# A change to a kernel

A Trainium2 kernel in raw Bass for eight cores. Each change is traced through the code before it is run; then its result is given, and at the end why.

## The inputs

The reference program's inputs, by name, type and shape, before any split over the cores:

~~~text
x: float32 [8, 64, 256]
ctx_768: float32 [8, 1601, 192]
L0_xattn_Wq: float32 [256, 1024]
L0_xattn_Wk: float32 [192, 1024]
L0_xattn_Wv: float32 [192, 1024]
L0_xattn_Wo: float32 [1024, 256]
L0_xattn_bo: float32 [256]
L0_attn_norm_w: float32 [256]
L0_attn_x_proj_w: float32 [144, 256]
L0_attn_dt_proj_w: float32 [256, 16]
L0_attn_dt_proj_b: float32 [256]
L0_attn_A_log: float32 [256, 64]
L0_attn_D: float32 [256]
L0_attn_out_proj_w: float32 [256, 256]
L0_ffn_weight: float32 [256, 256]
L0_ffn_bias: float32 [256]
~~~

## The kernel

This version passes the check below. Parts that the changes do not touch are left out, as marked.

~~~python
from contextlib import ExitStack
import numpy as np
import concourse.bass as bass
import concourse.mybir as mybir
F32 = mybir.dt.float32
F32R = mybir.dt.float32r
I32 = mybir.dt.int32
ALU = mybir.AluOpType
ACT = mybir.ActivationFunctionType
AX = mybir.AxisListType
P = 128
NCORES = 8
NQ, DM = 64, 256
NK, DC = 1601, 192
HEADS, DH = 16, 64
INNER = HEADS * DH
PAIRS = INNER // P
# ... lines 18 to 22 left out
KT = -(-NK // P)
KLAST = NK - (KT - 1) * P
NKP = NK + NK % 2
NG = 4
GROUPS = [(-(-KT * g // NG), -(-KT * (g + 1) // NG) - -(-KT * g // NG)) for g in range(NG)]
CHUNKS = [(k * P, min(n * P, NK - k * P)) for k, n in GROUPS]
RH, RW = DC + 2, 2 * DC + 2
PARTS = [(0, 32), (32, 32)]
NP = len(PARTS)
LAST = NP - 1
TILES = HEADS * NQ // P
TILE_PART = [p for p, (_, n) in enumerate(PARTS) for _ in range(HEADS * n // P)]
FIRST_TILE = [HEADS * q0 // P for q0, _ in PARTS]
LAST_TILE = [HEADS * (q0 + n) // P - 1 for q0, n in PARTS]
HEADS_IN = [P // n for _, n in PARTS]
RUNS = []
for part, (_, tokens_in) in enumerate(PARTS):
    if RUNS and RUNS[-1][2] == tokens_in:
        RUNS[-1] = (RUNS[-1][0], RUNS[-1][1] + 1, tokens_in)
    else:
        RUNS.append((part, 1, tokens_in))
# ... lines 44 to 48 left out
QGROUPS = HEADS // 4
EARLY_Q = -(-HEADS_IN[0] // 4)
Q_BATCHES = [(0, EARLY_Q), (EARLY_Q, EARLY_Q + 1), (EARLY_Q + 1, QGROUPS)]
WARM_UP = 11
PT_BUFS = 4
def tile_groups_needed(t):
    p = TILE_PART[t]
    return -(-HEADS_IN[p] * (t - FIRST_TILE[p] + 1) // 4)
SLOTS = TILES + 3
# ... lines 58 to 68 stand in the diff
        at = {"project": [0], "rsqrt": [0], "rs": [1], "dt_bias": [2], "softplus": [2], "dt": [3], "rows": [3],
              "dta": [4, 4, 5, 6, 7, 8, 0, 0], "dtx": [4],
              "u": [4, 4, 5, 7, 7, 8, 9, 9],
              "decay": [4, 5, 6, 7, 8, 9, 0, 0],
              "scan": [5, 6, 7, 8, 9, 10, 11, 12],
              "gate": [6, 7, 10, 11, 12, 13, 12, 13],
# ... lines 75 to 81 stand in the diff
REDUCE_ON_DVE = [[i for i in order if p == LAST and i in (6, 7)] for p, order in enumerate(REDUCE_ORDER)]
# ... lines 83 to 89 stand in the diff
def misc_turns():
# ... lines 91 to 102 stand in the diff
        for p, name, _ in at_step(step):
            if name == "project" and p < LAST:
                turns.append((name, p))
    return turns
MISC_TURNS = misc_turns()
def dta_on_act(p, i):
    return p == LAST and i in (6, 7)
def dta_on_dve(p, i):
    return p == LAST and i == 0
# ... lines 112 to 120 stand in the diff
def key_rows(kt):
    return P if kt < KT - 1 else KLAST
def build_program():
    nc = bass.Bass("TRN2", target_bir_lowering=False)
    def din(name, shape):
        return nc.dram_tensor(name, shape, F32, kind="ExternalInput").ap()
    x_d = din("x", [NQ, DM])
    ctx_d, ctxT_d = din("ctx", [NK, DC]), din("ctxT", [P + 2 * DT, NK])
    wq_d, wk_d = din("wq", [QGROUPS, P, 2, 256]), din("wk", [QGROUPS, P, 2, 256])
    wv_d, wo_d = din("wv", [DC, INNER]), din("wo", [P, PAIRS, DM])
    bo_d, fb_d = din("bo", [DM]), din("ffn_b", [DM])
    cols_d, negA_d = din("cols", [P, 6]), din("a_log", [P, 2, STATE])
    xp_dt_d, xpT_d = din("xp_dt", [RANK, DM]), din("xpT", [P, 2, 2 * STATE])
    dtwT_d, opT_d, fw_d = din("dtwT", [RANK, DM]), din("opT", [P, 2, DM]), din("ffn_w", [P, 2, DM])
    out_d = nc.dram_tensor("out", [NQ, DM], F32, kind="ExternalOutput").ap()
    bc_scratch = nc.dram_tensor("bc_scratch", [P * NQ], F32, kind="Internal").ap()
    es = ExitStack()
    def sb(name, shape, dt=F32):
        return es.enter_context(nc.sbuf_tensor(name, shape, dt))
    def sem(name):
        return es.enter_context(nc.semaphore(name))
# ... lines 142 to 145 left out
    wo, wo_sum, wo_mean = sb("wo_s", [P, PAIRS, DM]), sb("wo_sum", [P, PAIRS]), sb("wo_mean", [P, PAIRS])
    opT, opc, op_mean = sb("opT_s", [P, 2, DM]), sb("op_centered", [P, 2, DM]), sb("op_mean", [P, 2])
    xpT, WdtT, wdT = (sb(n, s) for n, s in (("xpT_s", [P, 2, 2 * STATE]), ("WdtT", [P, 2, DM]), ("wdT", [P, 2, DM])))
    negA, cols = sb("negA", [P, 2, STATE]), sb("cols_s", [P, 6])
    norm_c, dtb_c, D_c = cols[:, 0:2], cols[:, 2:4], cols[:, 4:6]
    bias_r, bo_r = sb("bias_r", [NQ, DM]), sb("bo_r", [NQ, DM])
    fw = sb("fw", [P, 2 * DM])
    fw_scale, fw_inv = sb("fw_scale", [P, 2 * DM // FP6_BLOCK]), sb("fw_inv", [P, 2 * DM // FP6_BLOCK])
    x0, xT0 = sb("x0", [NQ, DM]), sb("xT0", [P, 2, NQ])
    xb, xbT = sb("xb", [NQ, DM]), sb("xbT", [P, 2, NQ])
# ... lines 156 to 159 left out
    rows = sb("rows", [P, KT, RW], F32R)
    cmax, nmax = sb("cmax", [P, 2, NG]), sb("nmax", [P, 2])
    prob = sb("prob", [P, NK])
    ptH = [sb(f"ptH{i}", [P, 4, P], F32R) for i in range(PT_BUFS)]
    ptL = [sb(f"ptL{i}", [P, 4, P], F32R) for i in range(PT_BUFS)]
    oraw = sb("oraw", [P, RW])
    rinv, olow, osb = sb("rinv", [P, 1]), sb("olow", [P, DC]), sb("osb", [P, DC])
    oT = sb("oT", [P, 2, P])
    ao = sb("ao", [P, PAIRS, NQ])
# ... lines 169 to 179 left out
    dtx = [sb("dtx" + i, [P, 2, n]) for i, n in per_part]
    wsq = [sb("wsq" + i, [P, n]) for i, n in per_part]
    dsum = sb("dsum", [P, 2, PARTS[LAST][1]])
# ... lines 183 to 186 left out
    decay_buf = [sb(f"decay{k}", [P, swords[k]]) for k in range(2)]
# ... lines 188 to 194 left out
    bcr = [(ct[:].bitcast(F32) if p == LAST else bcr_buf)[:, 0:2 * STATE * n].rearrange("p (w s q) -> p w s q", w=2, s=STATE)
           for p, (_, n) in enumerate(PARTS)]
    HW = DM // 2
# ... lines 198 to 210 left out
    qd = bcr_buf[:, KT * DC:KT * DC + INNER].rearrange("p (m c) -> p m c", m=PAIRS)
    xp_dt, dtwT = (bcr_buf[0:RANK, KT * DC + INNER + DM * k:KT * DC + INNER + DM * k + DM] for k in range(2))
    fw_tmp = [decay_buf[1][:, 2048 + 2 * DM * i:2048 + 2 * DM * (i + 1)] for i in range(4)]
    bank = [es.enter_context(nc.psum_tensor(f"bank{i}", [P, 512], F32)) for i in range(8)]
    o_bank, misc = bank[6], bank[7]
    Q_BANK, QP_BANK = [bank[4], bank[5], bank[4]], [bank[6 + j % 2] for j in range(QGROUPS)]
    bc_ps = [(bank[0] if p == LAST else misc)[:, 0:n] for p, (_, n) in enumerate(PARTS)]
    z_ps = [(bank[1] if p == LAST else misc)[:, n:3 * n].rearrange("p (h q) -> p h q", h=2) for p, (_, n) in enumerate(PARTS)]
    ms_ps = [(bank[7] if p == LAST else misc)[:, 3 * n:4 * n] for p, (_, n) in enumerate(PARTS)]
    red_ps = [[bank[h + 2 * (p < LAST)][:, 0:256] for h in range(2)] for p in range(NP)]
    c_ps, out_ps, var_ps, fT_ps = bank[4], bank[5], bank[6], bank[2]
# ... lines 222 to 224 left out
    s_ct = [sem(f"ctx_columns_loaded{c}") for c in range(NG)]
    s_raw = [sem(f"ctx_rows_loaded{g}") for g in range(NG)]
# ... lines 227 to 237 left out
    s_wmean, s_woc, s_opc = sem("weight_means"), sem("wo_centered_ready"), sem("out_proj_centered_ready")
    s_xbc, s_xbt = sem("residual_centered"), sem("residual_transposed")
    s_scores, s_nmax, s_exp = sem("scores_summed"), sem("negmax"), sem("exp_done")
# ... lines 241 to 260 left out
    def wait(eng, s, value):
        if value > 0:
            eng.wait_ge(s, value)
# ... lines 264 to 268 left out
        def sync():
            eng.wait_ge(s, count[0])
# ... lines 271 to 274 left out
    def chunk(p, i):
        h, g = i % 2, i // 2
        return h, g, slice(g * NS[p], (g + 1) * NS[p])
    def tokens(p):
        return slice(PARTS[p][0], PARTS[p][0] + PARTS[p][1])
    def dta_done(p, i):
        if dta_on_dve(p, i):
            return s_dtaD, chunks_done(dta_on_dve, p, i, True)
        return s_dtaP, chunks_done(dta_on_pool, p, i, True)
    def u_done(p, i):
        on = u_on_dve(p, i)
        return (s_uD if on else s_uP), chunks_done(u_on_dve, p, i, on)
    def gate_done(p, i):
        on = gate_on_dve(p, i)
        return (s_gD if on else s_gP), chunks_done(gate_on_dve, p, i, on)
    def pt_of(t, g):
# ... lines 291 to 296 stand in the diff
    ACT_STATES = [act_states[2 * i:2 * i + 2] if i < 5 else act_states[10:] for i in range(6)]
    def decay_done(p, i):
        if dta_on_act(p, i):
            return s_dAx, act_states.index(NS[p] * i + NS[p] - 1) + 1
        return s_dA, sum(not dta_on_act(pp, ii) for pp in range(p + 1) for ii in range(NCH[pp] if pp < p else i + 1))
    def misc_turn(name, k):
        return MISC_TURNS.index((name, k))
    def qprime_columns(q, j, run):
        p0, count, n = run
# ... lines 306 to 314 left out
    def spread(v, p):
        return v.unsqueeze(1).broadcast_to([P, 2, PARTS[p][1]])
    QUANT_OPS = 13
    def quantize_op(eng, k, src, v, b, c2, d, scale, inv, out, factor=None):
        n = scale.shape[1]
        blocks = [P, n, FP6_BLOCK]
        c1 = out
        if k == 0:
            return eng.tensor_reduce(scale, by_block(src), AX.X, ALU.max, apply_absolute_value=True)
        if k == 1:
            return eng.tensor_scalar(scale, scale, 1.0 / FP6_MAX / 8, SCALE_FLOOR / 8, ALU.mult, ALU.max)
        if k == 2:
            return eng.reciprocal(inv, scale)
        if k == 3:
            return eng.tensor_tensor(by_block(v), by_block(src), inv.unsqueeze(2).broadcast_to(blocks), ALU.mult)
        if k == 4:
            return eng.tensor_tensor(b.bitcast(I32), v.bitcast(I32), exp_bits[:].broadcast_to([P, n * FP6_BLOCK]),
# ... lines 332 to 340 left out
        if k == 9:
            return eng.tensor_tensor(d, d, c1, ALU.subtract)
        if k == 10:
            return eng.tensor_tensor(b, b, c2, ALU.subtract)
        if k == 11:
            return eng.tensor_tensor(d, d, b, ALU.min)
        if factor is None:
            return eng.tensor_tensor(by_block(out), by_block(d), scale.unsqueeze(2).broadcast_to(blocks), ALU.mult)
        return eng.scalar_tensor_tensor(by_block(out), by_block(d), factor, scale.unsqueeze(2).broadcast_to(blocks),
                                        ALU.mult, ALU.mult)
    with es, nc.Block() as block:
        @block.sync
        def _(sp_):
# ... lines 354 to 361 left out
            def load_rows(g):
                k0, n = GROUPS[g]
                full = n if k0 + n < KT else n - 1
                src = ctx_d[k0 * P:(k0 + full) * P, :].rearrange("(k p) d -> p k d", k=full)
                sp_.dma_start(raw[:, k0:k0 + full, :], src).then_inc(s_raw[g], 16)
# ... lines 367 to 370 left out
            for c in range(NG):
# ... lines 372 to 374 left out
            for g in range(NG):
                load_rows(g)
            sp_.dma_start(wo[:], wo_d).then_inc(s_wo, 16)
# ... lines 378 to 386 left out
            for p, (q0, n) in enumerate(PARTS):
                sp_.wait_ge(s_bc, p + 1)
                mine = bc_scratch[P * q0:P * (q0 + n)]
                sp_.dma_start(mine.rearrange("(s q) -> s q", q=n), bc[p][:]).then_inc(s_bcst, 16)
                sp_.wait_ge(s_rowL, NG)
                sp_.wait_ge(s_qp, QGROUPS)
                sp_.wait_ge(s_wdt_mm, 1)
                if p == LAST:
                    sp_.wait_ge(s_scores, NG * TILES)
# ... lines 396 to 399 left out
                for w in range(2):
                    for k in range(BC_LOADS):
                        states = slice(STATE // BC_LOADS * k, STATE // BC_LOADS * (k + 1))
                        src = mine.rearrange("(w s q) -> w s q", w=2, q=n)[w, states]
# ... lines 404 to 408 left out
        def _(pool):
# ... lines 410 to 416 left out
            pool.memset(mean_mat[:], 1.0 / DM)
            pool.memset(exp_bits[:], 0x7F800000)
            pool.memset(rows[:, :, DC:DC + 1].bitcast(F32), 1.0)
            pool.memset(rows[:, :, DC + 1:RH].bitcast(F32), 0.0)
# ... lines 421 to 423 left out
            for c, (c0, n) in enumerate(CHUNKS):
                pool.wait_ge(s_ctTh, c + 1)
                low = ctT[DT:P, c0:c0 + n]
                pool.tensor_tensor(low, ctB[DT:P, c0:c0 + n], low.bitcast(F32), ALU.subtract).then_inc(s_ctT, 1)
            pool.wait_ge(s_ctT, NG)
            for g, (k0, n) in enumerate(GROUPS):
                pool.wait_ge(s_rowH, g + 1)
                full = n if k0 + n < KT else n - 1
                last = pool.tensor_tensor(rows[:, k0:k0 + full, RH:RW], raw[:, k0:k0 + full, :],
                                          rows[:, k0:k0 + full, 0:DC].bitcast(F32), ALU.subtract)
                if full < n:
                    link(last)
                    last = pool.tensor_tensor(rows[0:KLAST, KT - 1, RH:RW], raw[0:KLAST, KT - 1, :],
                                              rows[0:KLAST, KT - 1, 0:DC].bitcast(F32), ALU.subtract)
                last.then_inc(s_rowL, 1)
            pool.wait_ge(s_rowL, NG)
            pool.wait_ge(s_ident, 1)
# ... lines 441 to 449 stand in the diff
                rs0, rs1 = rs[p][:, 0, :], rs[p][:, 1, :]
                if name == "project":
# ... lines 452 to 457 stand in the diff
                    pool.memset(dA[p][:, :, :, 0], 0.0).then_inc(s_decay0, 1)
                    if p == 0:
                        pool.memset(hs[p][:, :, :, 0], 0.0).then_inc(s_carried, 1)
                if name == "project" and p < LAST:
                    pool.wait_ge(s_sq, p + 1)
                    pool.tensor_tensor(xw[p][:], rc[:, :, tokens(p)], norm_c[:].unsqueeze(2).broadcast_to([P, 2, n]), ALU.mult)
                    mark(pool.tensor_tensor(xD[p][:], rc[:, :, tokens(p)], D_c[:].unsqueeze(2).broadcast_to([P, 2, n]), ALU.mult))
                if name == "rs" and p < LAST:
# ... lines 466 to 471 left out
                if name == "dt_bias" and p < LAST:
                    pool.wait_ge(s_misc, misc_turn("project", p) + 1)
                    link(pool.tensor_tensor(zdt[p][:], zdt[p][:], spread(rs1, p), ALU.mult))
                    pool.tensor_tensor(zdt[p][:], zdt[p][:], dtb_c[:].unsqueeze(2).broadcast_to([P, 2, n]), ALU.add).then_inc(s_z[p], 1)
# ... lines 476 to 480 left out
                if name == "dt" and p < LAST:
# ... lines 482 to 486 left out
                if name == "dtx" and p < LAST:
                    sync()
                    pool.tensor_tensor(dtx[p][:], xw[p][:], dt_[p][:], ALU.mult).then_inc(s_dtx[p], 1)
                if name in ("dta", "u", "gate"):
                    h, g, s = chunk(p, i)
                if name == "dta" and dta_on_pool(p, i):
                    pool.tensor_tensor(dA[p][:, h, s, 1:], dt_[p][:, h, :].unsqueeze(1).broadcast_to([P, NS[p], n]),
                                       negA[:, h, s].unsqueeze(2).broadcast_to([P, NS[p], n]), ALU.mult).then_inc(s_dtaP, 1)
                if name == "u" and not u_on_dve(p, i):
                    pool.wait_ge(s_dtx[p], 1)
                    pool.wait_ge(s_bcr[p][0][g * BC_LOADS // SG[p]], 16)
                    pool.tensor_tensor(hs[p][:, h, s, 1:], dtx[p][:, h, :].unsqueeze(1).broadcast_to([P, NS[p], n]),
                                       bcr[p][:, 0, s, :], ALU.mult).then_inc(s_uP, 1)
                if name == "gate" and not gate_on_dve(p, i):
# ... lines 501 to 508 left out
        def _(act):
# ... lines 510 to 513 left out
            act.activation(x0guess[:], x0log[:], ACT.Exp, scale=-0.5).then_inc(s_guess, 1)
            act.wait_ge(s_x0T, 1)
            act.activation(xT0[:].rearrange("p h q -> p (h q)"), bank[5][:, 0:2 * NQ], ACT.Copy).then_inc(s_xT0, 1)
            def place_q(batch):
# ... lines 518 to 520 left out
                act.activation(qd[0:DH, 2 * j0:2 * j1, 0:NQ],
                               b[0:DH, 0:P * (j1 - j0)].rearrange("p (m q) -> p m q", q=NQ),
                               ACT.Copy, scale=DH ** -0.5).then_inc(s_qdA, j1 - j0)
            def qprime_high(j):
                act.wait_ge(s_qp, j + 1)
                for run in RUNS:
                    act.activation(qprime_columns(qpH, j, run), qprime_bank(j, run), ACT.Copy).then_inc(s_qpH, 1)
            def columns_tail(c):
                c0, n = CHUNKS[c]
                act.wait_ge(s_ct[c], 32)
                act.activation(ctT[:, c0:c0 + n], ctB[:, c0:c0 + n], ACT.Copy).then_inc(s_ctTh, 1)
            def rows_high(g):
                k0, n = GROUPS[g]
                full = n if k0 + n < KT else n - 1
                act.wait_ge(s_raw[g], 16 * (1 + (full < n)))
                last = act.activation(rows[:, k0:k0 + full, 0:DC], raw[:, k0:k0 + full, :], ACT.Copy)
                if full < n:
                    last = act.activation(rows[0:KLAST, KT - 1, 0:DC], raw[0:KLAST, KT - 1, :], ACT.Copy)
                last.then_inc(s_rowH, 1)
            def exp_of_chunk(t, c):
                c0, n = CHUNKS[c]
                act.wait_ge(s_nmax, t + 1)
                wait(act, s_pt, NG * (t - 1) + c + 1)
                act.activation(prob[:, c0:c0 + n], bank[c][:, 0:n], ACT.Exp,
                               bias=nmax[:, t % 2:t % 2 + 1]).then_inc(s_exp, 1)
            def high_of_group(t, g):
                k0, n = GROUPS[g]
                i = NG * t + g
                act.wait_ge(s_pt, i + 1)
                wait(act, s_pv, i + 1 - PT_BUFS)
                act.activation(ptH[i % PT_BUFS][:, 0:n, :], pt_of(t, g)[:, 0:n * P].rearrange("p (n q) -> p n q", n=n),
                               ACT.Copy).then_inc(s_ptH, 1)
            def copy_o(t):
                act.wait_ge(s_pv, NG * (t + 1))
                wait(act, s_o, t)
                act.activation(oraw[:], o_bank[:, 0:RW], ACT.Copy).then_inc(s_oraw, 1)
            def copy_oT(t):
                act.wait_ge(s_oT, t + 1)
                act.activation(oT[:, 0, :], oT_of(t)[:, 0:P], ACT.Copy)
                act.activation(oT[0:DT, 1, :], oT_of(t)[0:DT, P:2 * P], ACT.Copy).then_inc(
                    s_misc if t < TILES - 1 else s_last_oT, 1)
            def copy_ao(t):
                p = TILE_PART[t]
                m0 = (t - FIRST_TILE[p]) * HEADS_IN[p] // 2
                act.wait_ge(s_ao, t + 1)
                act.activation(ao[:, m0:m0 + HEADS_IN[p] // 2, tokens(p)],
                               ao_of(t)[:, 0:DH].rearrange("p (m q) -> p m q", q=PARTS[p][1]), ACT.Copy).then_inc(
                                   s_misc if t < TILES - 1 else s_last_ao, 1)
            def act_decays(batch):
                act.wait_ge(s_dt[LAST], 1)
                act.wait_ge(s_negA, 1)
                for k in ACT_STATES[batch]:
                    h, g, s = chunk(LAST, k // NS[LAST])
                    s0 = s.start + k % NS[LAST]
                    act.activation(dA[LAST][:, h, s0, 1:], dt_[LAST][:, h, :], ACT.Exp,
                                   scale=negA[:, h, s0:s0 + 1]).then_inc(s_dAx, 1)
            def tail(p, name, i):
                n = PARTS[p][1]
                if name == "rsqrt":
                    act.wait_ge(s_var, p + 1)
                    link(act.activation(rlog[:, :, 0:n], ve[:, :, 0:n], ACT.Ln))
                    act.activation(rguess[:, :, 0:n], rlog[:, :, 0:n], ACT.Exp, scale=-0.5).then_inc(s_rsq, 1)
                if name == "softplus":
                    act.wait_ge(s_z[p], 1)
                    if p < LAST:
                        link(act.activation(sp[p][:], zdt[p][:], ACT.Abs))
                        act.activation(dt_[p][:], zdt[p][:], ACT.Relu)
                        link(act.activation(sp[p][:], sp[p][:], ACT.Exp, scale=-1.0))
# ... lines 589 to 591 left out
                if name == "decay" and p > 0 and i == 0:
                    act.wait_ge(s_scan, CH0[p])
                    act.activation(hs[p][:, :, :, 0], hs[p - 1][:, :, :, PARTS[p - 1][1]], ACT.Copy).then_inc(s_carried, 1)
                if name == "decay" and p == LAST and i < len(ACT_STATES) - 1:
                    act_decays(i)
                if name == "decay" and not dta_on_act(p, i):
# ... lines 598 to 600 left out
                if name == "decay" and p == LAST and i == len(ACT_STATES) - 1:
                    act_decays(i)
                if name == "ffn_quant":
# ... lines 604 to 607 left out
                    act.activation(fguess[:], flog[:], ACT.Exp, scale=-0.5).then_inc(s_frsq, 1)
                if name == "ffn_transpose":
                    act.wait_ge(s_fT, 1)
                    act.activation(fqT[:].rearrange("p h q -> p (h q)"), fT_ps[:, 0:P], ACT.Copy).then_inc(s_fqT, 1)
            place_q(0)
            for c in range(NG):
                columns_tail(c)
            for j in range(EARLY_Q):
                qprime_high(j)
            place_q(1)
            for t in range(SLOTS):
                for c in range(NG):
# ... lines 620 to 627 stand in the diff
                        exp_of_chunk(t - 1, 3)
                    if 0 <= t - 2 < TILES - 1 and c == 1:
                        copy_o(t - 2)
                    if t == TILES and c == 2:
                        high_of_group(t - 1, 2)
# ... lines 633 to 638 stand in the diff
                        tail(p, name, i)
                    if t < TILES and c == 3:
                        exp_of_chunk(t, 0)
                    if t == 0 and c == 0:
                        qprime_high(EARLY_Q)
                    if t == 0 and 1 <= c <= 2:
                        rows_high(c - 1)
                    if t == 0 and c == NG - 1:
                        place_q(2)
# ... lines 648 to 651 left out
                    if step == WDT_STEP:
# ... lines 653 to 655 left out
                        act.wait_ge(s_wdt_mm, 1)
                        for k in range(2):
                            act.activation(xpT[:, k, :], xpT[:, k, :], ACT.Copy, scale=norm_c[:, k:k + 1])
                            last = act.activation(WdtT[:, k, :], misc[:, DM * k:DM * k + DM], ACT.Copy,
                                                  scale=norm_c[:, k:k + 1])
                        last.then_inc(s_misc, 1)
                    if step in WO_STEPS:
                        share = WO_STEPS.index(step)
                        each = PAIRS // len(WO_STEPS)
# ... lines 665 to 673 stand in the diff
                            act.activation(opc[:, k, :], opT[:, k, :], ACT.Copy, scale=1.0 / DM,
                                           accum_out=op_mean[:, k:k + 1]).then_inc(s_wmean, 1)
                    if step == XB_STEP:
                        act.wait_ge(s_xbt, 1)
                        act.activation(xbT[:].rearrange("p h q -> p (h q)"), misc[:, 0:2 * NQ], ACT.Copy).then_inc(s_misc, 1)
                    if step == FW_STEP:
                        act.wait_ge(s_fwT, 1)
                        act.activation(wdT[:].rearrange("p h d -> p (h d)"), misc[:], ACT.Copy).then_inc(s_misc, 1)
            for step in range(4 * SLOTS, LAST_STEP + 1):
# ... lines 683 to 685 left out
        def _(dve):
# ... lines 687 to 697 left out
            dve.tensor_scalar(x0[:], x0[:], mv[:, 0:1], x0rs[:], ALU.subtract, ALU.mult).then_inc(s_x0, 1)
# ... lines 699 to 705 left out
            def qprime_low(j):
                dve.wait_ge(s_qpH, (j + 1) * len(RUNS))
                for run in RUNS:
                    dve.tensor_tensor(qprime_columns(qpL, j, run), qprime_bank(j, run),
                                      qprime_columns(qpH, j, run).bitcast(F32), ALU.subtract).then_inc(s_qpL, 1)
            def columns(c):
# ... lines 712 to 715 left out
                dve.tensor_tensor(ctL[:, c0:c0 + n], ctA[:, c0:c0 + n], ctH[:, c0:c0 + n].bitcast(F32),
                                  ALU.subtract).then_inc(s_ctL, 1)
            def chunk_max(t, c):
                _, n = CHUNKS[c]
                dve.wait_ge(s_scores, NG * t + c + 1)
                ins = dve.tensor_reduce(cmax[:, t % 2, c:c + 1], bank[c][:, 0:n], AX.X, ALU.max)
                if c == NG - 1:
                    link(ins)
                    wait(dve, s_exp, NG * (t - 1))
                    dve.tensor_reduce(nmax[:, t % 2:t % 2 + 1], cmax[:, t % 2, :], AX.X, ALU.max,
                                      negate=True).then_inc(s_nmax, 1)
            def low_of_group(t, g):
                k0, n = GROUPS[g]
                i = NG * t + g
                dve.wait_ge(s_ptH, i + 1)
# ... lines 731 to 737 stand in the diff
                    else:
                        dve.wait_ge(s_pv, NG * (t + 1))
                    dve.reciprocal(rinv[:], o[:, DC:DC + 1]).then_inc(s_norm, 1)
                if k == 1:
                    dve.wait_ge(s_norm, 2 * t + 1)
                    dve.tensor_scalar(olow[:], o[:, RH:RW], rinv[:], None, ALU.mult).then_inc(s_norm, 1)
                if k == 2:
                    dve.wait_ge(s_norm, 2 * t + 2)
                    wait(dve, s_oT, t)
                    dve.scalar_tensor_tensor(osb[:], o[:, 0:DC], rinv[:], olow[:], ALU.mult, ALU.add).then_inc(s_o, 1)
            def add_out(t):
                p = TILE_PART[t]
                n, x = PARTS[p][1], rc[:, :, tokens(p)]
                if t == 0:
                    dve.wait_ge(s_misc, misc_turn("xb", 0) + 1)
                dve.wait_ge(s_op, t + 1)
                before = xbT[:, :, tokens(p)] if t == FIRST_TILE[p] else x
                dve.tensor_tensor(x, misc[:, 0:2 * n].rearrange("p (h q) -> p h q", h=2), before, ALU.add).then_inc(s_misc, 1)
                if t == LAST_TILE[p]:
                    dve.wait_ge(s_misc, misc_turn("out", t) + 1)
                    dve.tensor_tensor(sq[:, :, 0:n], x, x, ALU.mult).then_inc(s_sq, 1)
# ... lines 759 to 766 left out
            def tail(p, name, i):
# ... lines 768 to 771 left out
                if name == "project":
                    if p < LAST:
# ... lines 774 to 780 left out
                    if p < LAST:
                        dve.tensor_copy(zdt[p][:], z_ps[p]).then_inc(s_misc, 1)
                if name == "project" and p == LAST:
                    mark(dve.tensor_tensor(xw[p][:], x, norm_c[:].unsqueeze(2).broadcast_to([P, 2, n]), ALU.mult))
                    mark(dve.tensor_tensor(xD[p][:], x, D_c[:].unsqueeze(2).broadcast_to([P, 2, n]), ALU.mult))
                if name == "rs" and p == LAST:
# ... lines 787 to 789 left out
                if name == "dt_bias" and p == LAST:
# ... lines 791 to 794 left out
                    mark(dve.tensor_tensor(zdt[p][:], zdt[p][:], dtb_c[:].unsqueeze(2).broadcast_to([P, 2, n]), ALU.add))
# ... lines 796 to 799 left out
                if name == "dt" and p == LAST:
                    dve.wait_ge(s_sp, p + 1)
                    dve.scalar_tensor_tensor(dt_[p][:], zdt[p][:], 0.0, sp[p][:], ALU.max, ALU.add).then_inc(s_dt[p], 1)
                if name == "dtx" and p == LAST:
                    dve.wait_ge(s_dt[p], 1)
                    sync()
                    dve.tensor_tensor(dtx[p][:], xw[p][:], dt_[p][:], ALU.mult).then_inc(s_dtx[p], 1)
                if name in ("dta", "u", "scan", "gate"):
                    h, g, s = chunk(p, i)
                if name == "dta" and dta_on_dve(p, i):
# ... lines 810 to 813 left out
                    dve.tensor_tensor(dA[p][:, h, s, 1:], dt_[p][:, h, :].unsqueeze(1).broadcast_to([P, NS[p], n]),
                                      negA[:, h, s].unsqueeze(2).broadcast_to([P, NS[p], n]), ALU.mult).then_inc(s_dtaD, 1)
                if name == "u" and u_on_dve(p, i):
# ... lines 817 to 820 left out
                    dve.tensor_tensor(hs[p][:, h, s, 1:], dtx[p][:, h, :].unsqueeze(1).broadcast_to([P, NS[p], n]),
                                      bcr[p][:, 0, s, :], ALU.mult).then_inc(s_uD, 1)
                if name == "scan":
# ... lines 824 to 831 left out
                if name == "gate" and gate_on_dve(p, i):
# ... lines 833 to 836 left out
                if name == "bank":
                    dve.wait_ge(s_red, 2 * p + i + 1)
                    mark(dve.tensor_reduce(ysum[p][:, i, :], red_ps[p][i].rearrange("p (k q) -> p q k", q=n), AX.X, ALU.add))
                if name == "reduce" and i in REDUCE_ON_DVE[p]:
# ... lines 841 to 843 left out
                if name == "y":
                    sync()
                    if p == LAST:
# ... lines 847 to 878 left out
                if name == "ffn_out":
                    dve.wait_ge(s_fo, 1)
                    dve.scalar_tensor_tensor(out_sb[:], out_ps[0:NQ, 0:DM], out_mean[:], bias_r[:], ALU.add, ALU.add).then_inc(s_sum, 1)
            place_q(0)
            for c in range(NG // 2):
# ... lines 884 to 887 left out
            for c in range(NG // 2, NG):
                columns(c)
            for t in range(SLOTS):
                for c in range(NG):
                    step = 4 * t + c
                    if t < TILES:
                        if 0 <= t - 2 and c == 1:
                            normalize_o(t - 2, 0)
                        chunk_max(t, c)
                        if 0 <= t - 2 and c == 1:
                            normalize_o(t - 2, 1)
                        if 1 <= t:
# ... lines 900 to 921 stand in the diff
                        place_q(2)
                    if step in LATE_QK:
                        qprime_low(LATE_QK[step])
                    if step == XB_STEP - 2:
                        dve.wait_ge(s_xb, 16)
                        dve.wait_ge(s_vec, 16 * 3)
                        link(dve.tensor_tensor(xb[:], xb[:], bo_r[:], ALU.add))
                        link(dve.bn_stats(xst[:], xb[:]))
                        link(dve.bn_aggr(xmv[:], xst[:]))
                        dve.wait_ge(s_xT0, 1)
                        dve.tensor_scalar(xbc[:], xb[:], xmv[:, 0:1], None, ALU.subtract).then_inc(s_xbc, 1)
# ... lines 933 to 943 left out
        def _(pe):
# ... lines 945 to 948 left out
            for k in range(2):
                last = pe.transpose(bank[5][:, NQ * k:NQ * k + NQ], x0[:, P * k:P * k + P], ident[0:NQ, 0:NQ])
# ... lines 951 to 962 left out
            def project_qk(j):
                pe.wait_ge(s_wk[j], 16)
                need = min(j1 for _, j1 in Q_BATCHES if j < j1)
                wait(pe, s_qpL, (j - 1) * len(RUNS))
# ... lines 967 to 977 left out
            def scores(t, c):
# ... lines 979 to 986 left out
                wait(pe, s_exp, NG * (t - 1) + c + 1)
                o = bank[c][:, 0:n]
                keys = slice(c0, c0 + n)
# ... lines 990 to 1001 left out
            def transpose_group(t, g):
                k0, n = GROUPS[g]
                pe.wait_ge(s_exp, NG * t + g + 1)
                if t < TILES - 1 or g < 2:
                    wait(pe, s_ptL, NG * t + g - 1)
                for k in range(n):
                    m = key_rows(k0 + k)
                    last = pe.transpose(pt_of(t, g)[0:m, k * P:k * P + P], prob[:, (k0 + k) * P:(k0 + k) * P + m], ident[:])
                last.then_inc(s_pt, 1)
            def pv_group(t, g):
                k0, n = GROUPS[g]
                i = NG * t + g
                pe.wait_ge(s_ptL, i + 1)
                if t == 0:
# ... lines 1016 to 1028 stand in the diff
                pe.wait_ge(s_o, t + 1)
                if t < TILES - 1:
                    wait(pe, s_misc, misc_turn("o", t))
                pe.transpose(oT_of(t)[:, 0:P], osb[:, 0:P], ident[:])
                pe.transpose(oT_of(t)[0:DT, P:2 * P], osb[:, P:DC], ident[:]).then_inc(s_oT, 1)
            def project_v(t):
                p = TILE_PART[t]
                n = PARTS[p][1]
                if t == 0:
                    pe.wait_ge(s_wv, 32)
                if t < TILES - 1:
                    pe.wait_ge(s_misc, misc_turn("ao", t))
                else:
                    pe.wait_ge(s_last_oT, 1)
                heads = range(HEADS_IN[p])
                def head(k):
                    c = ((t - FIRST_TILE[p]) * HEADS_IN[p] + k) * DH
                    o = ao_of(t)[DH * (k % 2):DH * (k % 2) + DH, n * (k // 2):n * (k // 2) + n]
                    return slice(c, c + DH), o, slice(n * k, n * k + n)
                for k in heads:
                    c, o, q = head(k)
                    pe.matmul(o, wv_a[:, c], oT[:, 0, q], start=k < 2, stop=False)
                for k in heads:
                    c, o, q = head(k)
                    last = pe.matmul(o, wv_b[:, c], oT[0:DT, 1, q], start=False, stop=k >= HEADS_IN[p] - 2)
                last.then_inc(s_ao, 1)
            def project_out(t):
# ... lines 1056 to 1063 stand in the diff
                for h in range(2):
                    for m in range(m0, m0 + HEADS_IN[p] // 2):
                        last = pe.matmul(misc[:, n * h:n * h + n], wo[:, m, P * h:P * h + P], ao[:, m, tokens(p)],
                                         start=m == m0, stop=m == m0 + HEADS_IN[p] // 2 - 1)
                last.then_inc(s_op, 1)
            def tail(p, name, i):
                n = PARTS[p][1]
                tok = tokens(p)
                if name == "project":
                    turn = ("project", p) if p < LAST else ("out", LAST_TILE[p])
                    pe.wait_ge(s_misc, misc_turn(*turn) + (p == LAST))
# ... lines 1075 to 1086 left out
                if name == "rows":
# ... lines 1088 to 1090 left out
                    for m in range(PAIRS):
                        last = pe.matmul(var_ps[0:NQ, 1:2], ao[:, m, :], wo_mean[:, m:m + 1], start=m == 0, stop=m == PAIRS - 1)
                    last.then_inc(s_mean, 1)
                if name == "reduce" and i in REDUCE_ON_PE[p]:
                    h, g, s = chunk(p, i)
                    per = 256 // n
                    half = [k for k in REDUCE_ON_PE[p] if k % 2 == h]
                    pe.wait_ge(*gate_done(p, i))
                    for s0 in range(s.start, s.stop, per):
                        last = pe.matmul(red_ps[p][h], ident[:], dA[p][:, h, s0:s0 + per, 1:], start=i == half[0] and s0 == s.start,
                                         stop=i == half[-1] and s0 + per == s.stop)
                    if i == half[-1]:
                        last.then_inc(s_red, 1)
                    if i == half[0]:
                        pe.wait_ge(s_xD[p], 1)
                        pe.matmul(red_ps[p][h][:, 0:n], ident[:], xD[p][:, h, :], start=False, stop=False)
                if name == "y_proj":
# ... lines 1108 to 1114 left out
                    for h in range(2):
                        pe.matmul(out_ps[0:NQ, 0:DM], yT[:, h, :], opT[:, h, :], start=False, stop=False)
# ... lines 1117 to 1123 left out
                if name == "ffn_out":
                    pe.wait_ge(s_fqT, 1)
                    for h in range(2):
                        last = pe.matmul(out_ps[0:NQ, 0:DM], fqT[:, h, :], wdT[:, h, :], start=False, stop=h == 1)
                    last.then_inc(s_fo, 1)
            project_q(0)
            for j in range(EARLY_Q):
                project_qk(j)
            project_q(1)
            for t in range(SLOTS):
                for c in range(NG):
# ... lines 1135 to 1140 stand in the diff
                    if 1 <= t < TILES:
                        transpose_group(t - 1, c)
                    if t == TILES and c == 0:
                        transpose_group(t - 1, 0)
                    if 0 <= t - 2 < TILES - 1 and c == 0:
                        pv_group(t - 2, 3)
# ... lines 1147 to 1159 stand in the diff
                    if t == TILES and c == 2:
# ... lines 1161 to 1170 stand in the diff
                        project_q(2)
                    if step in LATE_QK:
                        project_qk(LATE_QK[step])
                    if step == WDT_STEP:
                        pe.wait_ge(s_small, 16 * 5)
                        pe.wait_ge(s_qpL, QGROUPS * len(RUNS))
                        wait(pe, s_misc, misc_turn("wdt", 0))
                        for k in range(2):
                            last = pe.matmul(misc[:, DM * k:DM * k + DM], xp_dt[:, P * k:P * k + P], dtwT,
                                             start=True, stop=True)
                        last.then_inc(s_wdt_mm, 1)
                    if step == XB_STEP:
                        pe.wait_ge(s_xbc, 1)
                        wait(pe, s_misc, misc_turn("xb", 0))
# ... lines 1185 to 1187 left out
                    if step == FW_STEP:
                        pe.wait_ge(s_fwq, QUANT_OPS)
                        wait(pe, s_misc, misc_turn("fw", 0))
                        for k in range(4):
                            h, o = k // 2, k % 2
                            last = pe.transpose(misc[:, P * k:P * k + P], fw[:, DM * o + P * h:DM * o + P * h + P], ident[:])
# ... lines 1194 to 1200 left out
def kernel(x, ctx_768, L0_xattn_Wq, L0_xattn_Wk, L0_xattn_Wv, L0_xattn_Wo, L0_xattn_bo, L0_attn_norm_w,
# ... lines 1202 to 1211 left out
    shared = {
# ... lines 1213 to 1215 left out
        "wo": whole(np.asarray(L0_xattn_Wo).reshape(PAIRS, P, DM).transpose(1, 0, 2)),
# ... lines 1217 to 1225 left out
    for b in range(NCORES):
        ctx = np.asarray(ctx_768[b])
        ctxT = ctx.T
        in_maps.append({"x": whole(np.asarray(x[b])), "ctx": whole(ctx),
# ... lines 1230 to 1232 left out
~~~

## The check

Each version is built for the chip and then run in the instruction-level simulator with its race detector on. The run must end, and the outputs must be finite and agree with the reference within bounds. A version can fail by a data race, a semaphore race, a deadlock, NaN or inf, wrong values, a read of memory that it has not written, or a refusal by the build. The simulator fills memory that was never written with NaN and refuses most reads of bytes that still belong to an earlier tile.

## Change 1, to the kernel above

~~~diff
--- before.py
+++ after.py
@@ -58,11 +58,11 @@
 def stages_of(p):
     if p < LAST:
         at = {"project": [0], "rsqrt": [0], "rs": [1], "dt_bias": [1], "softplus": [2], "dt": [2],
-              "dta": [3, 4, 5, 6, 7, 8, 9, 10], "dtx": [3],
-              "u": [3, 4, 4, 6, 7, 8, 9, 10],
-              "decay": [4, 4, 6, 6, 9, 9, 9, 9],
-              "scan": [4, 6, 8, 8, 8, 9, 13, 13],
-              "gate": [6, 11, 11, 11, 12, 13, 14, 15],
+              "dta": [3, 3, 3, 3, 4, 5, 6, 7], "dtx": [3],
+              "u": [4, 6, 3, 4, 5, 6, 7, 8],
+              "decay": [4, 4, 6, 6, 6, 11, 11, 11],
+              "scan": [6, 7, 7, 9, 15, 15, 16, 16],
+              "gate": [11, 11, 11, 11, 12, 13, 14, 15],
               "reduce": [13, 17, 17, 17, 17, 17, 17, 17],
               "bank": [23, 23], "y": [24]}
     else:
@@ -75,7 +75,7 @@
               "reduce": [7, 8, 11, 12, 13, 14, 13, 14],
               "bank": [14, 14], "y": [14], "y_proj": [19], "ffn_quant": [20], "ffn_transpose": [21], "ffn_out": [22]}
     return [(f"{name} {i}", step) for name, steps in at.items() for i, step in enumerate(steps)]
-TIMETABLE = sorted((4 * (LAST_TILE[p] + 3) + 1 + at, -p, k, *name.split())
+TIMETABLE = sorted((4 * (LAST_TILE[p] + 3) + at, -p, k, *name.split())
                    for p in range(NP) for k, (name, at) in enumerate(stages_of(p)))
 LAST_STEP = TIMETABLE[-1][0]
 REDUCE_ORDER = [[int(i) for _, pp, _, name, i in TIMETABLE if name == "reduce" and -pp == p] for p in range(NP)]
@@ -83,7 +83,7 @@
 REDUCE_ON_PE = [[i for i in order if i not in on_dve] for order, on_dve in zip(REDUCE_ORDER, REDUCE_ON_DVE)]
 WDT_STEP, XB_STEP, FW_STEP = 13, 9, 29
 LATE_QK = {4 + k: EARLY_Q + 1 + k for k in range(QGROUPS - EARLY_Q - 1)}
-WO_STEPS, OP_STEP = (6, 10), 14
+WO_STEPS, OP_STEP = (6, 9), 14
 FWQ_STEPS = [step for step in range(7, 4 * TILES) if step % 4 != 2]
 def at_step(step):
     return [(-p, name, int(i)) for when, p, _, name, i in TIMETABLE if when == step]
@@ -91,12 +91,16 @@
     turns = []
     for step in range(LAST_STEP + 1):
         t, c = step // 4, step % 4
-        if 0 <= t - 3 < TILES and c == 0:
-            turns.append(("out", t - 3))
-        if 0 <= t - 2 < TILES - 1 and c == 2:
+        if 0 <= t - 2 < TILES - 1 and c == (2 if t < TILES else 3):
             turns.append(("o", t - 2))
         if 0 <= t - 2 < TILES - 1 and c == 3:
             turns.append(("ao", t - 2))
+        if 0 <= t - 2 < TILES - 2 and c == 3:
+            turns.append(("out", t - 2))
+        if t == TILES + 1 and c == 2:
+            turns.append(("out", t - 3))
+        if t == TILES + 1 and c == 3:
+            turns.append(("out", t - 2))
         for name, when in (("wdt", WDT_STEP), ("xb", XB_STEP), ("fw", FW_STEP)):
             if step == when:
                 turns.append((name, 0))
@@ -112,9 +116,9 @@
 def dta_on_pool(p, i):
     return not dta_on_act(p, i) and not dta_on_dve(p, i)
 def u_on_dve(p, i):
-    return i < 6 if p == LAST else i < 3
+    return i < 6 if p == LAST else i < 2
 def gate_on_dve(p, i):
-    return i in ((0, 1, 6, 7) if p == LAST else (0,))
+    return p == LAST and i in (0, 1, 6, 7)
 def chunks_done(where, p, i, yes):
     n = sum(where(pp, ii) == yes for pp in range(p) for ii in range(NCH[pp]))
     return n + sum(where(p, ii) == yes for ii in range(i + 1))
@@ -291,6 +295,8 @@
         return bank[4 + g % 2] if t < TILES - 1 or g < 2 else bank[g - 2]
     def oT_of(t):
         return misc if t < TILES - 1 else bank[4]
+    def o_of(t):
+        return o_bank if t < TILES - 1 else bank[2]
     def ao_of(t):
         return misc if t < TILES - 1 else bank[5]
     act_states = [NS[LAST] * i + k for i in range(NCH[LAST]) if dta_on_act(LAST, i) for k in range(NS[LAST])]
@@ -441,9 +447,13 @@
             for k in range(2):
                 link(pool.tensor_tensor(fold[:, NQ * k:NQ * k + NQ], ident[:, 0:NQ], ident[:, NQ:P], ALU.add))
             pool.tensor_tensor(fold[:], fold[:], mean_mat[:], ALU.mult).then_inc(s_const, 1)
-            pool.wait_ge(s_wmean, 1)
-            pool.tensor_tensor(wo[:], wo[:], wo_mean[:].unsqueeze(2).broadcast_to([P, PAIRS, DM]), ALU.subtract).then_inc(s_woc, 1)
-            pool.wait_ge(s_wmean, 3)
+            half = PAIRS // len(WO_STEPS)
+            for k in range(len(WO_STEPS)):
+                pool.wait_ge(s_wmean, k + 1)
+                mine = slice(half * k, half * k + half)
+                pool.tensor_tensor(wo[:, mine], wo[:, mine], wo_mean[:, mine].unsqueeze(2).broadcast_to([P, half, DM]),
+                                   ALU.subtract).then_inc(s_woc, 1)
+            pool.wait_ge(s_wmean, len(WO_STEPS) + 2)
             pool.tensor_tensor(opc[:], opT[:], op_mean[:].unsqueeze(2).broadcast_to([P, 2, DM]), ALU.subtract).then_inc(s_opc, 1)
             def tail(p, name, i):
                 n = PARTS[p][1]
@@ -452,6 +462,7 @@
                     if p == 0:
                         pool.wait_ge(s_qpL, QGROUPS * len(RUNS))
                         pool.wait_ge(s_ctL, NG)
+                    if p == 1:
                         pool.wait_ge(s_fwq, QUANT_OPS)
                     if p >= 2:
                         pool.wait_ge(s_y, p - 1)
@@ -620,8 +631,6 @@
                     step = 4 * t + c
                     if 1 <= t <= TILES and c == 0:
                         exp_of_chunk(t - 1, 1)
-                    if 0 <= t - 3 and c == 0:
-                        copy_ao(t - 3)
                     if 1 <= t <= TILES and c == 0:
                         exp_of_chunk(t - 1, 2)
                     if 1 <= t <= TILES and c == 1:
@@ -633,6 +642,7 @@
                         high_of_group(t - 1, 3)
                     if 0 <= t - 2 < TILES and c == 3:
                         copy_oT(t - 2)
+                        copy_ao(t - 2)
                     if 1 <= t <= TILES and (t < TILES or c < 2):
                         high_of_group(t - 1, c)
                     for p, name, i in at_step(step):
@@ -665,9 +675,9 @@
                         act.wait_ge(s_wo, 16)
                         for k in range(each * share, each * (share + 1)):
                             mark(act.activation(wo[:, k, :], wo[:, k, :], ACT.Copy, accum_out=wo_sum[:, k:k + 1]))
-                        if step == WO_STEPS[-1]:
-                            sync()
-                            act.activation(wo_mean[:], wo_sum[:], ACT.Copy, scale=1.0 / DM).then_inc(s_wmean, 1)
+                        sync()
+                        mine = slice(each * share, each * (share + 1))
+                        act.activation(wo_mean[:, mine], wo_sum[:, mine], ACT.Copy, scale=1.0 / DM).then_inc(s_wmean, 1)
                     if step == OP_STEP:
                         act.wait_ge(s_small, 16 * 5)
                         for k in range(2):
@@ -731,7 +741,7 @@
                 dve.tensor_tensor(ptL[i % PT_BUFS][:, 0:n, :], pt_of(t, g)[:, 0:n * P].rearrange("p (n q) -> p n q", n=n),
                                   ptH[i % PT_BUFS][:, 0:n, :].bitcast(F32), ALU.subtract).then_inc(s_ptL, 1)
             def normalize_o(t, k):
-                o = oraw if t < TILES - 1 else o_bank
+                o = oraw if t < TILES - 1 else o_of(t)
                 if k == 0:
                     if t < TILES - 1:
                         dve.wait_ge(s_oraw, t + 1)
@@ -900,22 +910,22 @@
                             low_of_group(t - 1, c)
                         if 0 <= t - 2 and c == 1:
                             normalize_o(t - 2, 2)
-                        if 0 <= t - 3 and c == 0:
-                            add_out(t - 3)
+                        if 0 <= t - 2 and c == 3:
+                            add_out(t - 2)
                     if t == TILES and c == 0:
                         low_of_group(t - 1, 0)
                         normalize_o(t - 2, 0)
                         normalize_o(t - 2, 1)
                         low_of_group(t - 1, 1)
                         normalize_o(t - 2, 2)
-                        add_out(t - 3)
                     if t == TILES and c == 1:
                         low_of_group(t - 1, 2)
                         low_of_group(t - 1, 3)
-                    if t == TILES + 1 and c == 0:
+                    if t == TILES + 1 and c == 2:
                         for k in range(3):
                             normalize_o(t - 2, k)
-                    if TILES < t and c == 0:
+                        add_out(t - 3)
+                    if t == TILES + 2 and c == 0:
                         add_out(t - 3)
                     if t == 0 and c == NG - 1:
                         qprime_low(EARLY_Q)
@@ -1016,13 +1026,15 @@
                     pe.wait_ge(s_rowL, g + 1)
                 if t == 0 and g == 0:
                     pe.wait_ge(s_qpL, QGROUPS * len(RUNS))
-                if g == 0:
+                if g == 0 and t < TILES - 1:
                     wait(pe, s_oraw, t)
+                if g == 0 and t == TILES - 1:
+                    pe.wait_ge(s_exp, NG * t + 3)
                 for k in range(n):
                     m = key_rows(k0 + k)
-                    pe.matmul(o_bank[:, 0:RW], ptH[i % PT_BUFS][0:m, k, :], rows[0:m, k0 + k, :],
+                    pe.matmul(o_of(t)[:, 0:RW], ptH[i % PT_BUFS][0:m, k, :], rows[0:m, k0 + k, :],
                               start=k0 + k == 0, stop=False)
-                    last = pe.matmul(o_bank[:, 0:RH], ptL[i % PT_BUFS][0:m, k, :], rows[0:m, k0 + k, 0:RH],
+                    last = pe.matmul(o_of(t)[:, 0:RH], ptL[i % PT_BUFS][0:m, k, :], rows[0:m, k0 + k, 0:RH],
                                      start=False, stop=k0 + k == KT - 1)
                 last.then_inc(s_pv, 1)
             def transpose_o(t):
@@ -1056,8 +1068,7 @@
                 p = TILE_PART[t]
                 n = PARTS[p][1]
                 m0 = (t - FIRST_TILE[p]) * HEADS_IN[p] // 2
-                if t == 0:
-                    pe.wait_ge(s_woc, 1)
+                wait(pe, s_woc, (m0 + HEADS_IN[p] // 2 - 1) // (PAIRS // len(WO_STEPS)) + 1 if p == 0 else 0)
                 pe.wait_ge(s_misc, misc_turn("out", t))
                 if t == TILES - 1:
                     pe.wait_ge(s_last_ao, 1)
@@ -1135,6 +1146,8 @@
                     step = 4 * t + c
                     if t < TILES:
                         scores(t, c)
+                    if 0 <= t - 2 < TILES - 2 and c == 3:
+                        project_v(t - 2)
                     if t == 1 and c == 0:
                         pe.wait_ge(s_qdA, QGROUPS)
                         pe.wait_ge(s_qdD, QGROUPS)
@@ -1147,13 +1160,16 @@
                     if t == TILES and c == 0:
                         for g in range(1, NG):
                             transpose_group(t - 1, g)
-                    if 0 <= t - 3 and c == 0:
-                        project_out(t - 3)
                     if 1 <= t < TILES and c == 2:
                         pv_group(t - 1, 0)
                     if 1 <= t < TILES and c == 3:
                         pv_group(t - 1, 1)
+                    if 0 <= t - 2 < TILES - 2 and c == 3:
+                        project_out(t - 2)
+                    if 1 <= t < TILES and c == 3:
                         pv_group(t - 1, 2)
+                    if 0 <= t - 2 < TILES - 2 and c == 2:
+                        transpose_o(t - 2)
                     if t == TILES and c == 1:
                         pv_group(t - 1, 0)
                         pv_group(t - 1, 1)
@@ -1161,10 +1177,14 @@
                         pv_group(t - 1, 2)
                     if t == TILES and c == 3:
                         pv_group(t - 1, 3)
-                    if 0 <= t - 2 < TILES and c == 2:
                         transpose_o(t - 2)
-                    if 0 <= t - 2 < TILES and c == 3:
                         project_v(t - 2)
+                    if t == TILES + 1 and c == 2:
+                        transpose_o(t - 2)
+                        project_out(t - 3)
+                    if t == TILES + 1 and c == 3:
+                        project_v(t - 2)
+                        project_out(t - 2)
                     if t == 0 and c == 1:
                         project_qk(EARLY_Q)
                     if t == 0 and c == NG - 1:
~~~

### Trace

1. Hunks in diff order.
 - `stages_of(0)`: new steps for dta, u, decay, scan and gate. `reduce` stays `[13, 17, ...]`.
 - `TIMETABLE`: the base loses its `+ 1`, for both parts.
 - `WO_STEPS`: becomes (6, 9).
 - `misc_turns`: "out" moves from slot t+3 to slot t+2; "o" for tile 6 moves to c == 3; the last two "out" turns go to slot TILES+1.
 - `u_on_dve`, `gate_on_dve`: part 0 keeps two u chunks and no gate chunk on VectorE.
 - `o_of`: the last tile's output goes to bank[2], not bank 6.
 - Pool: wo is centred in two halves; `s_wmean` waits are 1, 2, 4; `s_fwq` wait moves to p == 1.
 - ACT: `copy_ao` moves next to `copy_oT`; wo means are made per half.
 - VectorE: `normalize_o` reads `o_of`; `add_out` moves; last normalize moves to slot 9, c == 2.
 - PE: `pv_group` writes `o_of(t)`; tile 7 waits on `s_exp`; `s_woc` wait is graded; order of transpose_o, project_v and project_out changes.

2. Constants: TILES = 8, FIRST_TILE = [0, 4], LAST_TILE = [3, 7], HEADS_IN = 4, NG = 4, SLOTS = 11. Part 0 base is 4·6 = 24, part 1 base is 4·10 = 40.

3. misc turns by hand. xb (step 9), o0 (10), ao0 and out0 (11), wdt (13), o1 (14), ao1 and out1 (15), and so on to out3 (23), project 0 (24), o4 (26), ao4 and out4 (27), fw (29), o5 (30), ao5 and out5 (31), o6 and ao6 (35), out6 (38), out7 (39). Does the PE follow this order? For t < 8, c == 2 ends in `transpose_o(t - 2)`, and c == 3 has `project_v(t - 2)` and then `project_out(t - 2)`. At step 35 come transpose_o(6) and project_v(6). At 38 come transpose_o(7), in bank 4, and project_out(6); at 39 project_v(7), in bank 5, and project_out(7). The order matches.

4. Can the middle slots deadlock? At c == 3, project_v(t-2) needs `copy_oT`, which ACT issues before `copy_ao`. `copy_ao` needs s_ao from project_v, which precedes transpose_group(t-1, 3) on PE. ACT's high_of_group(t-1, 3) comes after both, then VectorE's low_of_group and `add_out(t - 2)`, which waits for `project_out`, placed before pv_group(t-1, 2). No cycle appears.

5. Slot 8. VectorE at c == 0 waits on `s_oraw` 7, which ACT gives at c == 1 after high_of_group(7, 0); that needs the transpose of group 0 and `s_pv` 25, which pv_group(6, 0) gives earlier on PE. PE has issued pv_group(6, 3) by then. ACT's copy_oT(6) and copy_ao(6) at step 35 meet PE's transpose_o(6) and project_v(6) at step 35. This closes.

6. wo halves. ACT raises s_wmean to 1 at step 6, to 2 at step 9 and by two more at step 14. Pool waits for 1, 2 and `len(WO_STEPS) + 2` = 4. `each` = 4 pairs, and Pool's half = 4 as well. `project_out(0)`: (0 + 2 - 1) // 4 + 1 = 1; tile 1: 3 // 4 + 1 = 1; tile 2: 5 // 4 + 1 = 2; tile 3: 2. Part 1 skips the wait, but PE has already waited for 2. `sync()` precedes each wo_mean activation, so its wo_sum inputs are complete. Any wait on s_wmean in the left-out lines 1088 to 1090 cannot be checked.

7. The moved `s_fwq` wait concerns fw_tmp in decay_buf[1]. Which buffer dA[0] uses is in a left-out part, so no finding rests on it.

8. Bank[2] for tile 7. Writer: `pe.matmul(o_of(t)[:, 0:RW], ...)` at steps 33 to 35. Earlier reader: exp_of_chunk(7, 2), whose count is 4·7 + 3 = 31. The new `pe.wait_ge(s_exp, NG * t + 3)` gives 31. The max of chunk 2 precedes nmax, hence that exp. `pt_of(7, 2)` and `pt_of(7, 3)` are bank 0 and bank 1, so they stay clear. The start of the life closes.

9. Where does that life end? VectorE reads it in `normalize_o(7, k)`: `dve.reciprocal(rinv[:], o[:, DC:DC + 1])`, then `o[:, RH:RW]`, then `o[:, 0:DC]`. These stand under `if t == TILES + 1 and c == 2`, step 38. Who else names bank 2? `red_ps = [[bank[h + 2 * (p < LAST)][:, 0:256] ...` gives red_ps[0][0] = bank[2], columns 0 to 255. fT_ps is also bank[2], but its use is far later.

10. When does PE write red_ps[0][0]? Part 0 `reduce` 0 has at = 13, so the step is 24 + 13 = 37, slot 9, c == 1. REDUCE_ON_DVE is empty for part 0, so i = 0 is on PE, h = 0. Its code is `pe.wait_ge(*gate_done(p, i))`, then matmuls into `red_ps[p][h]` with `start` true at the first. PE issues transpose_o(7), which waits on `s_o` 8, only at step 38. PE thus has no wait on the last normalization before this write.

11. Could the gate wait imply it? gate_on_dve(0, 0) is now false, so the wait is s_gP >= 1. Pool's gate 0 of part 0 is at step 24 + 11 = 35. It consumes scan 0, at step 30 on VectorE. Pool's earlier part-0 work is dta up to step 31 and u up to 32. The later scans 4 to 7 (steps 39 and 40) feed gates 4 to 7, not gate 0. On this timetable nothing in that chain needs VectorE's step 38. The gate's own waits in lines 501 to 508 are left out, but its printed consumer and placement give no reason for it to follow normalize_o(7).

12. Could VectorE be protected from its side? normalize_o(7, 0) waits `s_pv` 32, set by pv_group(7, 3) at step 35. That orders it after the pv writes but not before the reduce at step 37. The pv-to-reduce order on PE holds, because MATMULs complete in program order, and it does not cover a VectorE reader. The two accesses share columns 0 to 255 (osb's 0 to 191, the sum at 192, and part of 194 onward). The Trainium skill's PSUM page says that any TensorE write and VectorE read of one bank and quadrant need a semaphore, even for different columns.

13. Was this free of conflict earlier? There the last tile stayed in o_bank, bank 6, and red_ps[0] used banks 2 and 3. The new `o_of` makes the overlap; the reduce also moved from step 38 to 37.

14. Remaining places. transpose_o(7) writes bank 4 after the pt readers have finished, since pv_group(7, 3) needed ptL of all groups. add_out(6) at step 38 stands after the normalizations, and PE issues project_out(6) after transpose_o(7), which those normalizations release. add_out(7) at step 40 follows project_out(7). These close. Before its first matmul the reduce at step 37 waits only for an early gate, so that matmul can run and no hang hides the race.

15. Weighing. The printed lines leave the reduce of part 0 into bank[2] unordered with the reads of tile 7's output from bank[2]. PE comes first in program steps, so the overwritten sum would also give wrong values, but a race detector meets the unordered pair first. Deadlock candidates closed. The forecast is a data race on PSUM bank 2; the residual doubt is a hidden wait in the Pool gate.

Verdict before the run: it fails with a data race (chance of passing: 6 in 100).

### Result

The version failed with a data race.

~~~text
PsumBankConflict: PSUM bank conflict (core 0): PE WRITE(bank2) and the earlier DVE READ(bank2) both use PSUM bank 2, partitions 0-31, and nothing orders them: the earlier instruction is DVE instruction #153 and engine PE is only synchronized with DVE instructions through #149.
Prior Instruction I-1017 : DVE TensorScalarPtr out=[dt.float32@osb_set:[[192, 128], [1, 192]]] in=[dt.float32@bank2_set:[[512, 128], [1, 192]], dt.float32@rinv_set:[[1, 128], [1, 1]], dt.float32@olow_set:[[192, 128], [1, 192]]] op0=AluOpType.mult reverse0=False op1=AluOpType.add reverse1=False apply_transpose=False is_tensor_scalar_addr=False is_scalar_tensor_tensor=True is_tensor_tensor_scan=False negate_second_output=False  update:S[o_normalized]++1
Current Instruction I-2033 :  PE Matmult out=[dt.float32@bank2_set:[[512, 128], [1, 256]]] in=[dt.float32@decay0_set+1:[[4224, 128], [33, 8], [1, 32]], dt.float32@ident_set:[[128, 128], [1, 128]]] start_tensor_calc=True stop_tensor_calc=False tile_size=(128, 128) tile_position=(0, 0) 
~~~

## Trying a fix

Step 12 found this fault: the PE write to bank2, 256 columns from decay0, is part 0's `reduce` 0; DVE instruction #153 (I-1017) is `normalize_o(7, 2)`, while PE knows DVE only through #149. PE needs `s_o` 8 before that write; waiting there keeps `o_of` and the timetable.

~~~diff
--- before.py
+++ after.py
@@ -1107,4 +1107,6 @@
                     per = 256 // n
                     half = [k for k in REDUCE_ON_PE[p] if k % 2 == h]
+                    if p < LAST and i == half[0]:
+                        pe.wait_ge(s_o, TILES)
                     pe.wait_ge(*gate_done(p, i))
                     for s0 in range(s.start, s.stop, per):
~~~

`s_o` reaches 8 on the last read of tile 7's output, so the wait orders all three DVE reads before PE overwrites bank 2. It should not deadlock: `normalize_o(7, k)` needs `s_pv` 32 and `s_oT` 7, both from PE's step 35, and DVE's printed work before it needs no reduce. The doubt left is a later fault in part 1 that this one hid, or one in left-out lines. Chance of passing: 80 in 100.

The patched version passed the check.

The patched version passed; it was not run on a chip. The patch cures the fault: `s_o` 8 follows DVE's last read of tile 7's output, and `red_ps[0][0]` is first written after it. It keeps `o_of` and the timetable, and gives up only the freedom to run reduction 0, and the little PE work queued before `transpose_o(7)`, ahead of that read. `transpose_o(7)` waits for the same count.

## Why change 1 failed

The deciding rule is on the Trainium skill's PSUM page: accesses by two engines to one bank and quadrant must be ordered, whichever bytes they touch. Before the change, tile 7's output stayed in bank 6 while part 0's reductions used banks 2 and 3, so these lines needed no wait for `s_o`.

A chip could be harmed too: PSUM does not arbitrate, a collision corrupts reads, and an early `start` matmul overwrites columns 0 to 255 of the attention output. Not run there.

The trace in hindsight. The forecast was right. Step 10 decided it, placing the reduction at step 37 and the wait for `s_o` 8 at step 38; steps 9, 11 and 12 supplied the shared bank and ruled out cover by the gate or by `s_pv` 32.

Step 15 is right that the reduction stands one step before the reads, but false in concluding from it that "the overwritten sum would also give wrong values": in the run the DVE read is the earlier instruction and the PE write the current one, so that read was not overwritten.

Step 7 left open which buffer `dA[0]` uses. The message shows it in `decay0`, whereas `fw_tmp` lies in `decay_buf[1]`. Step 11 left the Pool gate's unseen waits open; the message settles that they do not order PE after that DVE read.

To carry over. When a result is moved to another PSUM bank, or the steps around it are shifted, list every other name for that bank and check that the next use of it by another engine is ordered, by a wait or a chain of waits, after the last reader of the moved result.
